# Spreading the value-weight scaling and its power-of-two group scale over several attention periods and over the first gather loop

A Trainium2 kernel in raw Bass, reviewed for correctness before it was run.

## The reference

~~~python
import numpy as np
import jax
import jax.numpy as jnp
def _softmax(x, axis=-1):
    return jax.nn.softmax(x, axis=axis)
def _gelu(x):
    return jax.nn.gelu(x, approximate=True)
def _silu(x):
    return jax.nn.silu(x)
def _sigmoid(x):
    return jax.nn.sigmoid(x)
def _layernorm(x, axis=-1, eps=1e-05):
    m = jnp.mean(x, axis=axis, keepdims=True)
    v = jnp.var(x, axis=axis, keepdims=True)
    return (x - m) / jnp.sqrt(v + eps)
def _scatter_add(tgt, idx, src, axis=0):
    return tgt.at[idx].add(src)
def _segment_sum(src, seg, n):
    return jax.ops.segment_sum(src, seg, n)
kernel_name = 'mk_macaron_d1_jaxref_r8_72c62c'
def setup_inputs(seed: int=0):
    np.random.seed(seed)
    _w = jnp.asarray
    def _L0_attn_setup():
        import jax, jax.numpy as jnp
        import numpy as np
        BLOCK = 32
        NUM_HEADS = 16
        HEAD_DIM = 128
        FP4_GRID = jnp.array([0.0, 0.5, 1.0, 1.5, 2.0, 3.0, 4.0, 6.0], dtype=jnp.float32)
        def quantize_to_mxfp4(w, block_size=BLOCK):
            D, F = w.shape
            blocks = w.reshape(D // block_size, block_size, F)
            amax = jnp.max(jnp.abs(blocks), axis=1)
            e = jnp.floor(jnp.log2(jnp.maximum(amax, 1e-12) / 6.0))
            scale = jnp.exp2(e)
            v = blocks / scale[:, None, :]
            idx = jnp.argmin(jnp.abs(jnp.abs(v)[..., None] - FP4_GRID), axis=-1)
            codes = jnp.sign(v) * FP4_GRID[idx]
            return (codes.reshape(D, F).astype(jnp.float32), scale.astype(jnp.float32))
        def _mxfp4_matmul(x, codes, scales, block_size=BLOCK):
            w = codes * jnp.repeat(scales, block_size, axis=0)
            return x @ w
        key = jax.random.key(seed)
        ks = jax.random.split(key, 9)
        B, S, D = (2, 256, 256)
        feat = NUM_HEADS * HEAD_DIM
        x = jax.random.normal(ks[0], (B, S, D), dtype=jnp.float32)
        def make_w(k, din, dout):
            w = jax.random.normal(k, (din, dout), dtype=jnp.float32) * (1.0 / np.sqrt(din))
            return quantize_to_mxfp4(w, BLOCK)
        wq_codes, wq_scales = make_w(ks[1], D, feat)
        wk_codes, wk_scales = make_w(ks[2], D, feat)
        wv_codes, wv_scales = make_w(ks[3], D, feat)
        wo_codes, wo_scales = make_w(ks[4], feat, D)
        bq = jnp.zeros((feat,), jnp.float32)
        bk = jnp.zeros((feat,), jnp.float32)
        bv = jnp.zeros((feat,), jnp.float32)
        bo = jnp.zeros((D,), jnp.float32)
        return {'x': x, 'wq_codes': wq_codes, 'wq_scales': wq_scales, 'bq': bq, 'wk_codes': wk_codes, 'wk_scales': wk_scales, 'bk': bk, 'wv_codes': wv_codes, 'wv_scales': wv_scales, 'bv': bv, 'wo_codes': wo_codes, 'wo_scales': wo_scales, 'bo': bo}
    _L0_attn_in = _L0_attn_setup()
    def _L0_ffn_setup():
        import jax, jax.numpy as jnp
        import numpy as np
        B, S, D = (2, 256, 256)
        E, TOP_K = (16, 2)
        F_EXP, F_SH = (128, 256)
        def _reference_tuple_inner(hidden_states, router_w, gate_w, up_w, down_w, shared_gate_w, shared_up_w, shared_down_w):
            b, s, d = hidden_states.shape
            flat = hidden_states.reshape(-1, d)
            T = flat.shape[0]
            router_logits = flat @ router_w.T
            probs = jax.nn.softmax(router_logits, axis=-1)
            topk_w, topk_idx = jax.lax.top_k(probs, TOP_K)
            topk_w = topk_w / jnp.sum(topk_w, axis=-1, keepdims=True)
            shared = jax.nn.silu(flat @ shared_gate_w) * (flat @ shared_up_w) @ shared_down_w
            flat_idx = topk_idx.reshape(-1)
            flat_w = topk_w.reshape(-1)
            token_ids = jnp.repeat(jnp.arange(T), TOP_K)
            order = jnp.argsort(flat_idx)
            sorted_tok = token_ids[order]
            sorted_w = flat_w[order]
            group_sizes = jnp.bincount(flat_idx, length=E).astype(jnp.int32)
            xs = flat[sorted_tok]
            g = jax.lax.ragged_dot(xs, gate_w, group_sizes)
            u = jax.lax.ragged_dot(xs, up_w, group_sizes)
            h = jax.nn.silu(g) * u
            dn = jax.lax.ragged_dot(h, down_w, group_sizes)
            routed = jnp.zeros_like(flat).at[sorted_tok].add(sorted_w[:, None] * dn)
            output = (shared + routed).reshape(b, s, d)
            return (output, router_logits)
        key = jax.random.key(seed)
        ks = jax.random.split(key, 8)
        scale = 0.02
        return {'hidden_states': jax.random.normal(ks[0], (B, S, D), jnp.float32), 'router_w': jax.random.normal(ks[1], (E, D), jnp.float32) * scale, 'gate_w': jax.random.normal(ks[2], (E, D, F_EXP), jnp.float32) * scale, 'up_w': jax.random.normal(ks[3], (E, D, F_EXP), jnp.float32) * scale, 'down_w': jax.random.normal(ks[4], (E, F_EXP, D), jnp.float32) * scale, 'shared_gate_w': jax.random.normal(ks[5], (D, F_SH), jnp.float32) * scale, 'shared_up_w': jax.random.normal(ks[6], (D, F_SH), jnp.float32) * scale, 'shared_down_w': jax.random.normal(ks[7], (F_SH, D), jnp.float32) * scale}
    _L0_ffn_in = _L0_ffn_setup()
    _d = {'L0_attn_x': _L0_attn_in['x'], 'L0_attn_wq_codes': _L0_attn_in['wq_codes'], 'L0_attn_wq_scales': _L0_attn_in['wq_scales'], 'L0_attn_bq': _L0_attn_in['bq'], 'L0_attn_wk_codes': _L0_attn_in['wk_codes'], 'L0_attn_wk_scales': _L0_attn_in['wk_scales'], 'L0_attn_bk': _L0_attn_in['bk'], 'L0_attn_wv_codes': _L0_attn_in['wv_codes'], 'L0_attn_wv_scales': _L0_attn_in['wv_scales'], 'L0_attn_bv': _L0_attn_in['bv'], 'L0_attn_wo_codes': _L0_attn_in['wo_codes'], 'L0_attn_wo_scales': _L0_attn_in['wo_scales'], 'L0_attn_bo': _L0_attn_in['bo'], 'L0_ffn_router_w': _L0_ffn_in['router_w'], 'L0_ffn_gate_w': _L0_ffn_in['gate_w'], 'L0_ffn_up_w': _L0_ffn_in['up_w'], 'L0_ffn_down_w': _L0_ffn_in['down_w'], 'L0_ffn_shared_gate_w': _L0_ffn_in['shared_gate_w'], 'L0_ffn_shared_up_w': _L0_ffn_in['shared_up_w'], 'L0_ffn_shared_down_w': _L0_ffn_in['shared_down_w']}
    _x0 = _d['L0_attn_x']
    _d['L0_attn_x'] = jax.random.normal(jax.random.fold_in(jax.random.key(seed), 1), (4, 512, 256), dtype=_x0.dtype)
    del _x0
    return _d
def reference(L0_attn_x, L0_attn_wq_codes, L0_attn_wq_scales, L0_attn_bq, L0_attn_wk_codes, L0_attn_wk_scales, L0_attn_bk, L0_attn_wv_codes, L0_attn_wv_scales, L0_attn_bv, L0_attn_wo_codes, L0_attn_wo_scales, L0_attn_bo, L0_ffn_router_w, L0_ffn_gate_w, L0_ffn_up_w, L0_ffn_down_w, L0_ffn_shared_gate_w, L0_ffn_shared_up_w, L0_ffn_shared_down_w):
    def _L0_attn_ref(x, wq_codes, wq_scales, bq, wk_codes, wk_scales, bk, wv_codes, wv_scales, bv, wo_codes, wo_scales, bo):
        import jax, jax.numpy as jnp
        import numpy as np
        BLOCK = 32
        NUM_HEADS = 16
        HEAD_DIM = 128
        FP4_GRID = jnp.array([0.0, 0.5, 1.0, 1.5, 2.0, 3.0, 4.0, 6.0], dtype=jnp.float32)
        def quantize_to_mxfp4(w, block_size=BLOCK):
            D, F = w.shape
            blocks = w.reshape(D // block_size, block_size, F)
            amax = jnp.max(jnp.abs(blocks), axis=1)
            e = jnp.floor(jnp.log2(jnp.maximum(amax, 1e-12) / 6.0))
            scale = jnp.exp2(e)
            v = blocks / scale[:, None, :]
            idx = jnp.argmin(jnp.abs(jnp.abs(v)[..., None] - FP4_GRID), axis=-1)
            codes = jnp.sign(v) * FP4_GRID[idx]
            return (codes.reshape(D, F).astype(jnp.float32), scale.astype(jnp.float32))
        def _mxfp4_matmul(x, codes, scales, block_size=BLOCK):
            w = codes * jnp.repeat(scales, block_size, axis=0)
            return x @ w
        B, S, D = x.shape
        q = _mxfp4_matmul(x, wq_codes, wq_scales) + bq
        k = _mxfp4_matmul(x, wk_codes, wk_scales) + bk
        v = _mxfp4_matmul(x, wv_codes, wv_scales) + bv
        q = q.reshape(B, S, NUM_HEADS, HEAD_DIM)
        k = k.reshape(B, S, NUM_HEADS, HEAD_DIM)
        v = v.reshape(B, S, NUM_HEADS, HEAD_DIM)
        scores = jnp.einsum('bqhd,bkhd->bhqk', q, k) / jnp.sqrt(jnp.float32(HEAD_DIM))
        attn = jax.nn.softmax(scores, axis=-1)
        out = jnp.einsum('bhqk,bkhd->bqhd', attn, v).reshape(B, S, NUM_HEADS * HEAD_DIM)
        return _mxfp4_matmul(out, wo_codes, wo_scales) + bo
    def _L0_ffn_ref(hidden_states, router_w, gate_w, up_w, down_w, shared_gate_w, shared_up_w, shared_down_w):
        import jax, jax.numpy as jnp
        import numpy as np
        B, S, D = (2, 256, 256)
        E, TOP_K = (16, 2)
        F_EXP, F_SH = (128, 256)
        def _reference_tuple_inner(hidden_states, router_w, gate_w, up_w, down_w, shared_gate_w, shared_up_w, shared_down_w):
            b, s, d = hidden_states.shape
            flat = hidden_states.reshape(-1, d)
            T = flat.shape[0]
            router_logits = flat @ router_w.T
            probs = jax.nn.softmax(router_logits, axis=-1)
            topk_w, topk_idx = jax.lax.top_k(probs, TOP_K)
            topk_w = topk_w / jnp.sum(topk_w, axis=-1, keepdims=True)
            shared = jax.nn.silu(flat @ shared_gate_w) * (flat @ shared_up_w) @ shared_down_w
            flat_idx = topk_idx.reshape(-1)
            flat_w = topk_w.reshape(-1)
            token_ids = jnp.repeat(jnp.arange(T), TOP_K)
            order = jnp.argsort(flat_idx)
            sorted_tok = token_ids[order]
            sorted_w = flat_w[order]
            group_sizes = jnp.bincount(flat_idx, length=E).astype(jnp.int32)
            xs = flat[sorted_tok]
            g = jax.lax.ragged_dot(xs, gate_w, group_sizes)
            u = jax.lax.ragged_dot(xs, up_w, group_sizes)
            h = jax.nn.silu(g) * u
            dn = jax.lax.ragged_dot(h, down_w, group_sizes)
            routed = jnp.zeros_like(flat).at[sorted_tok].add(sorted_w[:, None] * dn)
            output = (shared + routed).reshape(b, s, d)
            return (output, router_logits)
        return _reference_tuple_inner(hidden_states, router_w, gate_w, up_w, down_w, shared_gate_w, shared_up_w, shared_down_w)[0]
    x = L0_attn_x
    x = x + 0.5 * _L0_ffn_ref(_layernorm(x, axis=-1), L0_ffn_router_w, L0_ffn_gate_w, L0_ffn_up_w, L0_ffn_down_w, L0_ffn_shared_gate_w, L0_ffn_shared_up_w, L0_ffn_shared_down_w)
    x = x + _L0_attn_ref(_layernorm(x, axis=-1), L0_attn_wq_codes, L0_attn_wq_scales, L0_attn_bq, L0_attn_wk_codes, L0_attn_wk_scales, L0_attn_bk, L0_attn_wv_codes, L0_attn_wv_scales, L0_attn_bv, L0_attn_wo_codes, L0_attn_wo_scales, L0_attn_bo)
    x = x + 0.5 * _L0_ffn_ref(_layernorm(x, axis=-1), L0_ffn_router_w, L0_ffn_gate_w, L0_ffn_up_w, L0_ffn_down_w, L0_ffn_shared_gate_w, L0_ffn_shared_up_w, L0_ffn_shared_down_w)
    return x
_drawn_inputs = setup_inputs
def setup_inputs(seed=0):
    import zlib
    import numpy as np
    out = dict(_drawn_inputs(seed))
    spreads = {'L0_attn_bq': (0.0, 0.8),
     'L0_attn_bk': (0.0, 0.8),
     'L0_attn_bv': (0.0, 0.1),
     'L0_attn_bo': (0.0, 0.1)}
    factors = {'L0_attn_wq_scales': 4.059,
     'L0_attn_wk_scales': 4.066,
     'L0_attn_wv_scales': 3.757,
     'L0_ffn_router_w': 7.428,
     'L0_ffn_gate_w': 6.953,
     'L0_ffn_up_w': 6.878,
     'L0_ffn_down_w': 6.869,
     'L0_ffn_shared_gate_w': 3.429,
     'L0_ffn_shared_up_w': 3.391,
     'L0_ffn_shared_down_w': 3.392}
    for name, (base, spread) in spreads.items():
        noise = np.random.default_rng([zlib.crc32(name.encode()), seed]).standard_normal(out[name].shape)
        drawn = base * np.exp(spread * noise) if base else spread * noise
        out[name] = jnp.asarray(drawn.astype(out[name].dtype))
    for name, factor in factors.items():
        out[name] = (out[name] * factor).astype(out[name].dtype)
    return out
~~~

## The kernel before

This version passed the check below.

Parts that the change does not touch are left out, as marked.

~~~python
from contextlib import ExitStack
import concourse.bass as bass
from concourse import mybir
P = 128
F32 = mybir.dt.float32
F32R = mybir.dt.float32r
BF16 = mybir.dt.bfloat16
F16 = mybir.dt.float16
I32 = mybir.dt.int32
U32 = mybir.dt.uint32
ALU = mybir.AluOpType
ACT = mybir.ActivationFunctionType
AX_X = mybir.AxisListType.X
SP_ENGINE = mybir.EngineType.SP
PE_ENGINE = mybir.EngineType.PE
POOL_ENGINE = mybir.EngineType.Pool
B, S, D = 4, 512, 256
NTOK = B * S
NT = NTOK // P
KT = D // P
H, HD = 16, 128
QB = S // P
NE, TOPK, FE, FS = 16, 2, 128, 256
HG = 4
NG = H // HG
UNITS = B * H
LN_EPS = 1e-5
ROOT_SEED = float(0x5F3759DF)
SM_SCALE = float(HD) ** -0.5
P_SCALE = 2.0 ** 15
RUNS = 3
SEG = RUNS * NE
REGION = NTOK + P
SPARE = NE * REGION
XROWS = SPARE + P
FILL = P * NE // P
NR = 48
NPAIR = NR // 2
W_SH = KT * 2 * FS + (FS // P) * D
W_EX = KT * 2 * FE + D
CH = W_EX
SH_CHUNKS = W_SH // CH
NCHUNK = SH_CHUNKS + NE
STAGES = 4
RESULTS = 3
EARLY = (1, 2)
FIRST_PRE = 3
SECOND_PRE = 9
PART = 2 * HD
PARTS_G = 4 * HG
C_ID, C_IOTA, C_S = 0, 128, 144
C_T = C_S + SEG + 1
C_FILL = C_T + 2
C_ROW = C_FILL + 2
WORDS = NR // 4
C_NEED = C_ROW + NPAIR + WORDS
C_N = C_NEED + NPAIR
GROUPS = (1, 3) + 5 * (4,)
FIRST_RUN = 4
assert ((QB - 1) * S * TOPK - NE * (P - 1)) / P > 2 * FIRST_RUN - 1
MOST = 20
assert ((QB - 1) * S * TOPK + NE * (P - 1)) // P <= 2 * MOST
BLANKS = -(-(NR - 2 * FIRST_RUN) * P // REGION)
SMALLEST = 1e-30
EXPONENT = 23
UP = 127 + 11 + 63
DOWN = 254 - UP - 15
COMBINE_AT = {21: (0, 1, 2), 22: (3, 4, 5), 23: (6, 7)}
SLOW_FROM = 9
O_XT = 0
O_SH = O_XT + 2 * KT * NTOK
O_Z = O_SH + 2 * W_SH
O_SMALL = O_Z + NE * 2 * W_EX
O_T1 = O_Z + 25600
FREE = 8192
O_V = O_Z + FREE + 2 * 2 * KT * HG * HD
R_WORDS = O_SMALL + 3072
Y_WORDS = NT * D
O_PM = Y_WORDS
O_RAW = O_PM + QB * S
WORK = O_RAW + 3 * CH
def wait(eng, sem, value):
    if value > 0:
        eng.wait_ge(sem, value)
class Carver:
    def __init__(self, tensor, start=0):
# ... lines 87 to 104 left out
SEMAPHORES = (
# ... lines 106 to 113 left out
    "r_hhi r_hlo r_dn r_ev comb0 comb1 out "
    "wprep q k v s o y q_hi q_lo k_hi k_lo v_hi v_lo max exp sums rsum p_a p_b peak_out peak_in total alpha o_hi o_lo y_add sh_out sh_in"
).split()
def build(nc, t):
    with ExitStack() as ctx:
        def sb(name, shape, dt=F32):
            return ctx.enter_context(nc.sbuf_tensor(name, shape, dt))
        m = Views()
        m.X = sb("X", [P, NT, D])
        with nc.sbuf_tensor("under_sh", [P, O_SH], F32), \
             nc.sbuf_tensor("turned0", [P, 2, 2, 2, QB, P], F16) as turned0, \
             nc.sbuf_tensor("under_v", [P, O_V - O_SH - QB * S], F32), \
             nc.sbuf_tensor("V", [P, 2, 2, QB, HG * HD], F16) as m.V, \
             nc.sbuf_tensor("under_1", [P, O_T1 - O_V - 2 * QB * HG * HD], F32), \
             nc.sbuf_tensor("turned1", [P, 2, 2, 2, QB, P], F16) as turned1:
            m.turned = (turned0, turned1)
        R = sb("R", [P, R_WORDS], F32R)
# ... lines 131 to 161 left out
        m.bank = [ctx.enter_context(nc.psum_tensor(f"bank{i}", [P, 512], F32)) for i in range(8)]
        m.xs_dram = [nc.dram_tensor(f"xs_dram{f}", (XROWS, D), F32, kind="Internal").ap() for f in range(2)]
        m.xs_words = [xs.rearrange("n (d w) -> (n d) w", w=1) for xs in m.xs_dram]
        m.y_tiles = nc.dram_tensor("y_tiles", (NR * P, D), F32, kind="Internal").ap()
        m.peak_dram = nc.dram_tensor("peak_dram", (NG, P), F32, kind="Internal").ap()
        m.sh_dram = nc.dram_tensor("sh_dram", (P, 2 * W_SH), F32, kind="Internal").ap()
        m.w_dram = nc.dram_tensor("w_dram", (NE, P, 2 * W_EX), F32, kind="Internal").ap()
# ... lines 169 to 205 left out
        m.begin, m.shift, m.own, m.skipped = c.cut(SEG + 1), c.cut(SEG), c.cut(NE), c.cut(QB)
        m.alpha = m.own[:, 0:2 * NG].rearrange("p (g n) -> p g n", g=NG)
        assert CH <= 4 * D
        m.sg_first = Pw[:, 4 * D:4 * D + 2 * S].rearrange("p (j n) -> p j n", j=2)
# ... lines 210 to 217 left out
        m.hT2 = m.xT[:, :, :, 0:S].rearrange("p l j n -> p j l n")
        m.raw = Rw[:, 0:2 * 4 * PART].rearrange("p (c b n) -> p c b n", c=2, b=4)
        m.peaks = m.raw[:, 1, 0, :]
        m.peak = m.raw[:, 1, 1, 0:4]
        s = {}
        def sem(name):
            s[name] = ctx.enter_context(nc.semaphore(name if len(name) > 2 else f"a_{name}"))
# ... lines 225 to 237 left out
        def _(sp):
            sync_program(nc, sp, t, m, s)
        @block.gpsimd
        def _(pool):
            pool_program(nc, pool, m, s)
# ... lines 243 to 251 left out
XS_F = 32 * (NR // NT)
PUT_F = 16 * (NPAIR // RESULTS)
STORE_AT = 11
PART_AT = {13: 0, 15: 1, 17: 2, 19: 3}
COUNT = (2 * QB * NE, 2 * QB * NE + NT * NE)
TABLE = (COUNT[1], COUNT[1] + NPAIR + WORDS)
def chunk_place(m, c):
    if c < SH_CHUNKS:
        return [m.Wsh[:, l, c * CH:(c + 1) * CH] for l in range(2)]
    return [m.We[:, c - SH_CHUNKS, l, :] for l in range(2)]
def shared_banks(f, step):
    return (6, 0) if f == 0 and step < EARLY[0] else (0, 6)
def gate_bank(f, k):
    return {(1, 6): 2, (1, 7): 4}.get((f, k), 4 + k % 2)
def up_bank(f, k):
    return {(1, 6): 3, (1, 7): 0}.get((f, k), shared_banks(f, k // 2)[0] + k % 2)
def down_bank(f, step, i):
    return (5, 1)[i] if (f, step) == (1, 3) else shared_banks(f, step)[1] + i
def shared_place(m, f, k):
    if k < 2 * EARLY[f]:
        return m.sg_first[:, k % 2].rearrange("p (i d) -> p i d", i=2)
    return m.sg_later[:, k % 2]
def turned_h(m, f, step):
    return m.hT2 if (f, step) in ((1, 1), (1, 3)) else m.hT
LANDING = {(0, 0): 0, (0, 2): 2, (0, 3): 3, (1, 0): 0, (1, 1): 1}
def landing(m, f, b, k, i):
    if (f, b) in LANDING:
        q, half = LANDING[f, b], i % 2
        at = q * S + half * D
        return m.xT[:, k, i // 2, at:at + D].bitcast(F32)
    if (f, b) == (1, B - 1):
        return m.yx[:, k, i, :]
    return m.yb[:, 0, k, i, :]
def s_bank(m, qb):
    return m.bank[2 + qb]
def halves(a):
    return a.rearrange("p (i d) -> p i d", i=2)
def batch_of(u):
    return (u // HG) % B
def group_of(u):
    return u // (HG * B)
LATE = {2: ("Ta", 1, 0), 3: ("V", 4), 4: ("V", 6), 6: ("Ta", 2, 0), 7: ("V", 8), 8: ("V", 10),
        10: ("Ta", 3, 0), 11: ("V", 12), 12: ("V", 14),
        55: ("V", 58), 56: ("T1", 0, 0), 57: ("L1", 0), 58: ("V", 61), 59: ("V", 63), 60: ("T1", 1, 0),
        61: ("L1", 1), 63: ("T1", 2, 0)}
END = {2: ("Ta", 1, 1), 3: ("V", 5), 4: ("V", 7), 6: ("Ta", 2, 1), 7: ("V", 9), 8: ("V", 11),
       10: ("Ta", 3, 1), 11: ("V", 13), 12: ("V", 15)}
END.update({t: ("V", t + 3) for t in range(13, 53)})
END.update({53: ("V", 56), 54: ("V", 57), 55: ("V", 59), 56: ("T1", 0, 1), 57: ("V", 60), 58: ("V", 62),
            59: ("R1", 0), 60: ("T1", 1, 1), 62: ("R1", 1), 63: ("T1", 2, 1)})
PERIODS = UNITS + 2
COMBINE = {2: (2, 0), 3: (2, 1), 6: (3, 0), 7: (3, 1)}
STATS = {0: ("a", 1), 4: ("a", 2), 8: ("a", 3), 54: ("1", 0), 58: ("1", 1)}
STATS_END = {61: ("1", 2)}
CHOOSE = {57: 0, 61: 1}
CHOSEN = {59: 0, 62: 1}
RSTD = {u + 1: x for u, x in list(STATS.items()) + list(STATS_END.items())}
def weight_work():
    work = {1: [("o", 0, 0)], 2: [("o", 0, 1)], 3: [("o", 0, 2)], 4: [("o", 0, 3)]}
    for g in range(1, NG):
        first = 16 * g
        for hh in range(HG):
            at = 4 + hh // 2 if g == 1 else first - 8 + hh // 2
            work.setdefault(at, []).append(("v", g, hh))
        for hh in range(HG):
            work.setdefault(first - HG + hh, []).extend([("q", g, hh), ("k", g, hh)])
        for hh in range(HG):
            work.setdefault(first + max(0, hh - 1), []).append(("o", g, hh))
    return work
WEIGHTS_AT = weight_work()
FETCH_LAST = {1: (0, 1, 2), 2: (3, 4, 5), 3: (6, 7)}
BIAS_O = {18: (0,), 19: (1, 2), 20: (3,)}
PRESPLIT = {21: 0, 22: 1, 23: 2, 26: 3, 27: 4, 33: 5, 34: 6, 35: 7, 36: 8, 37: 9, 38: 10, 39: 11, 42: 12, 43: 13,
            49: 14, 50: 15}
assert sorted(PRESPLIT.values()) == list(range(NE))
EXPERT_AT = {30: 0, 31: 1, 41: 2, 45: 3, 46: 4, 52: 5, 60: 6, 61: 7, 62: 8}
EMPTY_FROM = 3
SCALED = {6: 1, 26: 2, 42: 3}
def part_of(kind, g, hh):
    return g * PARTS_G + {"v": hh, "q": HG + 2 * hh, "k": HG + 2 * hh + 1, "o": 3 * HG + hh}[kind]
def whole_block(m, u, l, kb):
    return m.turned[u % 2][:, :, :, l, kb, :].rearrange("p h q n -> p (h q) n")
def sync_program(nc, sp, t, m, s):
    def x_load(q):
        sp.dma_start(m.X[:, QB * q:QB * q + QB, :], t["x"][q * S:(q + 1) * S, :]
                     .rearrange("(p t) d -> p t d", p=P)).then_inc(m.x_in[q], 16)
    def chunk(c):
        wait(sp, s["w_lo"], c - STAGES + 1)
        sp.dma_start(m.stg[c % STAGES], t["ffn_w"][:, c * CH:(c + 1) * CH]).then_inc(m.staged[c % STAGES], 16)
    x_load(0)
    x_load(1)
    sp.dma_start(m.cst[:], t["consts"]).then_inc(s["cst_in"], 16)
    sp.dma_start(m.rwT[:], t["router"].rearrange("p (k e) -> p k e", k=KT)).then_inc(s["rw_in"], 16)
    x_load(2)
    sp.dma_start(m.tri_one, t["tri_one"]).then_inc(s["cst_in"], 16)
    chunk(0)
    x_load(3)
    chunk(1)
    chunk(2)
    sp.dma_start(m.bias[:], t["attn_bias"].rearrange("p (a h) -> p a h", a=3)).then_inc(s["b_in"], 16)
    sp.dma_start(m.xs_dram[0][SPARE:XROWS, :], t["empty"][:, 0:D]).then_inc(s["empty"], 16)
    def empty_spare():
        sp.dma_start(m.xs_dram[1][SPARE:XROWS, :], t["empty"][:, 0:D]).then_inc(s["empty"], 16)
    def flip(u, half):
        sp.wait_ge(s["p_a"], QB * u + 2 * half + 2)
        sp.wait_ge(s["p_b"], QB * u + 2 * half + 2)
        wait(sp, s["o"], u - 1)
        sp.dma_start_transpose(m.turned[u % 2][:, half].rearrange("p q l b n -> p (q l b) n"),
                               m.planes[:, 2 * half:2 * half + 2].rearrange("p q l n -> p (q l n)"))\
            .then_inc(m.flipped[half], 16)
    def store(f, p):
        sp.wait_ge(s["r_ev"], NPAIR * f + p + 1)
        if f == 0 and p == FIRST_RUN:
            sp.wait_ge(s["blank"], 16 * BLANKS)
        sp.dma_start(m.y_tiles[2 * p * P:(2 * p + 2) * P, :].rearrange("(j p) d -> p j d", p=P),
                     m.dnb[:, p % RESULTS].rearrange("p (j d) -> p j d", j=2)).then_inc(m.put[p % RESULTS], 16)
    def part(n):
        b = n % 4
        wait(sp, s["wprep"], n - 3)
        sp.dma_start(m.raw[:, :, b, :], t["parts"][n].rearrange("p (c n) -> p c n", c=2)).then_inc(m.raw_in[b], 16)
    def tile_loads(f):
        sp.wait_ge(s[f"toff{f}"], 1)
        sp.wait_ge(s["scat0"], 16 * TOPK * (NT - QB) * (f + 1))
        done = 0
        for group in GROUPS:
            if done == FIRST_RUN:
                sp.wait_ge(s["scat_3"], 16 * TOPK * QB * (f + 1))
                sp.wait_ge(s["empty"], 32 if f else 16)
                sp.wait_ge(s[f"fill{f}"], 16)
            _, words = nc.values_load_multi_w_load_instructions(
# ... lines 382 to 418 left out
    for u in range(UNITS):
# ... lines 420 to 423 left out
        for kind, g, hh in WEIGHTS_AT.get(u + 1, ()):
            part(part_of(kind, g, hh))
        if u == 11:
            sp.wait_ge(s["comb0"], B)
# ... lines 428 to 433 left out
        if u in EXPERT_AT:
            e = EXPERT_AT[u]
            sp.wait_ge(s["pre_out"], 16 * (e + 1))
            if e >= 5:
                sp.wait_ge(s["v"], 48 if e == 5 else 64)
            if e == 8:
                sp.wait_ge(s["o"], UNITS - 4)
# ... lines 441 to 467 left out
def pool_program(nc, pool, m, s):
    rows_of = lambda q: m.rows[:, QB * q:QB * q + QB, :]
    def to_experts(f, q, k):
        for i in range(QB):
            n = QB * q + i
            nc.gpsimd.indirect_dma_start(
                out=m.xs_dram[f], out_offset=bass.IndirectOffsetOnAxis(ap=m.pos[:, k, n:n + 1], axis=0),
                in_=rows_of(q)[:, i, :], in_offset=None).then_inc(s["scat0" if q < QB - 1 else "scat_3"], 16)
    def fetch(f, b, j):
        k, i = j // QB, j % QB
        n = QB * b + i
        nc.gpsimd.indirect_dma_start(
            out=landing(m, f, b, k, i), out_offset=None, in_=m.y_tiles,
            in_offset=bass.IndirectOffsetOnAxis(ap=m.gpos[:, k, n:n + 1], axis=0))\
            .then_inc((m.y_first, m.y_in)[k][b], 16)
    def stored(f, b):
        if b == 0:
            pool.wait_ge(s["need"], f + 1)
        _, counts = nc.values_load_multi_w_load_instructions(
            m.need[0:1, RESULTS * b:RESULTS * (b + 1)], engines=[POOL_ENGINE], min_val=16, max_val=PUT_F * (f + 1))
        for sem, n in zip(m.put, counts):
            pool.wait_ge(sem, n)
            pool.sem_inc(s["there"], 1)
        pool.wait_ge(s["gpos"], TOPK * B * f + TOPK * (b + 1))
    pool.wait_ge(s["cst_in"], 32)
    for q in range(QB):
        pool.wait_ge(s["xn_act0"], QB * (q + 1) - 2)
        pool.wait_ge(s["xn_dve0"], 2)
        pool.wait_ge(s["pos0"], q + 1)
        to_experts(0, q, 0)
        to_experts(0, q, 1)
    pool.wait_ge(s["behind"], 1)
    pool.wait_ge(s["xt_hi0"], KT * QB)
    nc.gpsimd.indirect_dma_start(
        out=m.xs_words[0], out_offset=bass.IndirectOffsetOnAxis(ap=m.fill[:, 0:1], axis=0),
        in_=m.any_rows[0], in_offset=None).then_inc(s["fill0"], 16)
    st = Steps(pool, s["pool_steps"])
    pool.wait_ge(s["b_in"], 16)
    nc.gpsimd.tensor_scalar(m.bias[:, 0, :], m.bias[:, 0, :], SM_SCALE, None, ALU.mult).then_inc(s["bias"], 1)
    nc.gpsimd.tensor_scalar(m.bias[:, 2, :], m.bias[:, 2, :], P_SCALE, None, ALU.mult).then_inc(s["bias"], 1)
    values = [("v", 0, i) for i in range(HG)]
    others = [(a, 0, i) for i in range(HG) for a in "qk"]
    def scaled(kind, g, hh):
        n = part_of(kind, g, hh)
        pool.wait_ge(m.raw_in[n % 4], 16 * (n // 4 + 1))
        codes, scales = m.raw[:, 0, n % 4, :], m.raw[:, 1, n % 4, :]
        if kind == "q":
            st.link(nc.gpsimd.tensor_scalar(scales, scales, SM_SCALE, None, ALU.mult))
        st.link(nc.gpsimd.tensor_tensor(codes, codes, scales, ALU.mult))
    def fold(a, n):
        while n > 1:
            n //= 2
            st.link(nc.gpsimd.tensor_tensor(a[:, 0:n], a[:, 0:n], a[:, n:2 * n], ALU.add))
    def group_scale(g):
        squares, one_head = m.peaks, m.raw[:, 1, 2, :]
        for i in range(HG):
            codes = m.raw[:, 0, part_of("v", g, i) % 4, :]
            st.link(nc.gpsimd.tensor_tensor(one_head if i else squares, codes, codes, ALU.mult))
            if i:
                st.link(nc.gpsimd.tensor_tensor(squares, squares, one_head, ALU.add))
        fold(squares, KT * HD)
        nc.gpsimd.dma_start(m.peak_dram[g:g + 1, :].rearrange("a p -> p a"), squares[:, 0:1])\
            .then_inc(s["peak_out"], 16)
        pool.wait_ge(s["peak_out"], 16 * (g + 1))
        nc.gpsimd.dma_start(squares[:, 0:P], m.peak_dram[g:g + 1, :].broadcast_to([P, P])).then_inc(s["peak_in"], 16)
        pool.wait_ge(s["peak_in"], 16 * (g + 1))
        fold(squares, P)
        nc.gpsimd.tensor_scalar(m.peak[:, 0:1], squares[:, 0:1], SMALLEST, None, ALU.add).then_inc(s["total"], 1)
        pool.wait_ge(s["alpha"], 2 * g + 2)
        heads = m.bias[:, 2, HG * g:HG * g + HG]
        st.link(nc.gpsimd.tensor_scalar(heads, heads, m.alpha[:, g, 0:1], None, ALU.mult))
    def halved(kind, g, hh):
        codes = m.raw[:, 0, part_of(kind, g, hh) % 4, :]
        if kind == "v":
            st.link(nc.gpsimd.tensor_scalar(codes, codes, m.alpha[:, g, 0:1], None, ALU.mult))
            wait(pool, s["v"], 16 * g - 16)
            hi, lo = (m.Wv[:, g % 2, l, :, hh * HD:(hh + 1) * HD] for l in range(2))
            src = codes.rearrange("p (k n) -> p k n", k=KT)
        else:
            hi, lo = (m.Wh[:, hh, "qko".index(kind), l, :] for l in range(2))
            src = codes
            if g > 0:
                pool.wait_ge(s["y" if kind == "o" else kind], 16 * g - 3 + hh)
        st.link(nc.gpsimd.tensor_copy(hi, src))
        nc.gpsimd.tensor_tensor(lo, src, hi.bitcast(F32), ALU.subtract).then_inc(s["wprep"], 1)
    def weights(kind, g, hh):
        scaled(kind, g, hh)
        halved(kind, g, hh)
    def value_weights(g, hh):
        scaled("v", g, hh)
        if hh == HG - 1:
            group_scale(g)
            for i in range(HG):
                halved("v", g, i)
    def turned(u):
        for half in range(2):
            pool.wait_ge(m.flipped[half], 16 * (u + 1))
    def presplit(e):
        pool.wait_ge(s["pre_in"], 16 * (e + 1))
        wait(pool, s["pre_out"], 16 * e)
        src = m.pre_raw[:, e % 2, :]
        hi, lo = (m.pre_w[:, l, :].bitcast(F32R) for l in range(2))
        nc.gpsimd.tensor_copy(hi, src).then_inc(s["pre_mul"], 1)
        pool.wait_ge(s["pre_mul"], 2 * e + 1)
        nc.gpsimd.tensor_tensor(lo, src, m.pre_w[:, 0, :], ALU.subtract).then_inc(s["pre_mul"], 1)
    pool.wait_ge(s["blank"], 16 * BLANKS)
    stored(0, 0)
    pool.wait_ge(s["gu"], 2)
    for j in range(TOPK * QB):
        pool.wait_ge(s["r_ev"], SLOW_FROM + j)
        fetch(0, 0, j)
    for value in values:
        scaled(*value)
    group_scale(0)
    pool.wait_ge(s["r_dn"], NPAIR)
    halved(*values[0])
    stored(0, 1)
    pool.wait_ge(s["r_xt"], MOST)
    for j in range(TOPK * QB):
        fetch(0, 1, j)
        if j < HG - 1:
            halved(*values[j + 1])
        else:
            weights(*others[j - HG + 1])
    stored(0, 2)
    pool.wait_ge(s["gu"], 6)
    for j in range(TOPK * QB):
        fetch(0, 2, j)
        if j < HG - 1:
            weights(*others[HG + 1 + j])
    def normalize(q):
        pool.wait_ge(s["rstd1"], q + 1)
        for i in range(QB * q, QB * q + QB):
            nc.gpsimd.tensor_scalar(m.rows[:, i, :], m.X[:, i, :], m.mv[:, i, 0:1], m.rstd[:, 0, i:i + 1],
                                    ALU.subtract, ALU.mult).then_inc(s["xn_pool1"], 1)
        pool.wait_ge(s["xn_pool1"], QB * (q + 1))
    rank = m.rk_sb.rearrange("p (t e) -> p t e", e=NE).unsqueeze(1).broadcast_to([P, TOPK, QB, NE])
    def positions(q):
        g, hot = nc.gpsimd, m.hot[:, q % 2]
        pool.wait_ge(s["rk_sb"], q + 1)
        st.link(g.tensor_tensor(hot, hot, rank, ALU.mult))
        for n in (8, 4, 2, 1):
            st.link(g.tensor_tensor(hot[:, :, :, 0:n], hot[:, :, :, 0:n], hot[:, :, :, n:2 * n], ALU.add))
        g.tensor_copy(m.pos[:, :, QB * q:QB * q + QB], hot[:, :, :, 0]).then_inc(s["posp"], 1)
    def place(q, k, i):
        n = QB * q + i
        nc.gpsimd.indirect_dma_start(
            out=m.xs_dram[1], out_offset=bass.IndirectOffsetOnAxis(ap=m.pos[:, k, n:n + 1], axis=0),
            in_=rows_of(q)[:, i, :], in_offset=None).then_inc(s["scat0" if q < QB - 1 else "scat_3"], 16)
    def scatters(q, js):
        for j in js:
            place(q, j // QB, j % QB)
    for t in range(1, UNITS + 1):
        turned(t - 1)
        for kind, g, hh in WEIGHTS_AT.get(t, ()):
            if kind == "v":
                value_weights(g, hh)
            else:
                weights(kind, g, hh)
        if t == 1:
            stored(0, 3)
            pool.wait_ge(s["gu"], 8)
        for j in FETCH_LAST.get(t, ()):
            fetch(0, 3, j)
        for b in BIAS_O.get(t, ()):
            if b == 0:
                pool.wait_ge(s["bo_in"], 16)
            pool.wait_ge(s["y_add"], B)
            xb = m.X[:, QB * b:QB * b + QB, :]
            nc.gpsimd.tensor_tensor(xb, xb, m.bo.unsqueeze(1).broadcast_to([P, QB, D]), ALU.add).then_inc(s["bo"], 1)
        if t in PRESPLIT:
            presplit(PRESPLIT[t])
        if t == 55:
            pool.wait_ge(s["pre_out"], 16 * NE)
            pool.wait_ge(s["bo"], B)
            normalize(0)
        if t == 59:
            normalize(1)
        if t == 60:
            positions(0)
            pool.wait_ge(s["posp"], 1)
            scatters(0, range(2))
        if t == 61:
            scatters(0, range(2, 6))
        if t == 62:
            normalize(2)
            scatters(0, range(6, 8))
        if t == 63:
            positions(1)
            pool.wait_ge(s["posp"], 2)
            scatters(1, range(3))
    scatters(1, range(3, 8))
    pool.wait_ge(s["pos1"], 1)
    to_experts(1, 2, 0)
    to_experts(1, 2, 1)
    pool.wait_ge(s["pos1"], 2)
    pool.wait_ge(s["xn_act1"], 2)
# ... lines 665 to 668 left out
    pool.wait_ge(s["e_in"], 16 * NE)
    nc.gpsimd.indirect_dma_start(
        out=m.xs_words[1], out_offset=bass.IndirectOffsetOnAxis(ap=m.fill[:, 0:1], axis=0),
        in_=m.any_rows[1], in_offset=None).then_inc(s["fill1"], 16)
# ... lines 673 to 692 left out
def act_program(nc, act, t, m, s):
# ... lines 694 to 724 left out
    def shared_hi(f, k):
        act.wait_ge(s["h"], 2 * QB * f + k + 1)
        if (f, k // 2) == (1, 3):
            act.wait_ge(s["comb1"], 2)
            act.wait_ge(s["dn"], 2 * QB + 4)
        else:
            wait(act, s["dn"], 2 * QB * f + 2 * (k // 2))
        nc.scalar.activation(halves(turned_h(m, f, k // 2)[:, k % 2, 0, :]), shared_place(m, f, k), ACT.Copy).then_inc(s["h_hi"], 1)
# ... lines 733 to 825 left out
    def exp_(u, qb):
        act.wait_ge(s["max"], 4 * u + (qb + 1))
        wait(act, s["rsum"], 2 * (u - 1) + qb // 2 + 1)
        nc.scalar.activation(s_bank(m, qb)[:], s_bank(m, qb)[:], ACT.Exp, bias=m.mx[:, qb:qb + 1], scale=1.0,
                             accum_out=m.sm[:, qb:qb + 1]).then_inc(s["exp"], 1)
    def scaled(u, half):
        done = 4 * u + 2 * half + 2
        pair = slice(2 * half, 2 * half + 2)
# ... lines 834 to 846 left out
    def extra(event, bk):
        kind, *at = event
        if kind == "V":
            v_hi(*at, bk)
        elif kind in ("Ta", "T1"):
            xt_hi(kind[1], *at, bk)
        elif kind == "L1":
            act.wait_ge(s["lg1"], at[0] + 1)
            wait(act, s["l_read1"], at[0])
            nc.scalar.activation(m.lg_sb, bank[bk][:, 0:2 * QB * NE], ACT.Copy).then_inc(s["lg_sb"], 1)
        else:
            act.wait_ge(s["rank1"], at[0] + 1)
            wait(act, s["posp"], at[0])
# ... lines 860 to 866 left out
    exp_(0, 1)
    scaled(0, 0)
    p_a(0, 0)
    p_a(0, 1)
    exp_(0, 2)
    exp_(0, 3)
    scaled(0, 1)
    qk_hi(1, m.qT, "q", 1, 0)
    p_a(0, 2)
# ... lines 876 to 879 left out
    for u in range(1, PERIODS):
# ... lines 881 to 887 left out
        if u < UNITS:
            exp_(u, 0)
            exp_(u, 1)
            scaled(u, 0)
        if u in RSTD:
            rstd(*RSTD[u])
# ... lines 894 to 898 left out
        if u < UNITS:
            exp_(u, 2)
            exp_(u, 3)
            scaled(u, 1)
        if u + 1 < UNITS:
            qk_hi(0, m.kT, "k", u + 1, 1)
# ... lines 905 to 927 left out
def dve_program(nc, dve, m, s):
# ... lines 929 to 943 left out
    def variance(ph, q):
        v_.tensor_scalar(m.ln[:, q % 2, 0, :], m.mv[:, QB * q:QB * q + QB, 1], LN_EPS, None, ALU.add)\
            .then_inc(s[f"ve{ph}"], 1)
    lnact = [0]
    def rstd(ph, q):
# ... lines 949 to 954 left out
        st.link(v_.tensor_tensor(b, a, r0, ALU.mult))
        st.link(v_.scalar_tensor_tensor(out=m.rstd[:, 0, tiles], in0=b, scalar=1.5, in1=r0, op0=ALU.add, op1=ALU.mult))
        v_.scalar_tensor_tensor(out=m.rstd[:, 1, tiles], in0=m.mv[:, tiles, 0], scalar=-1.0,
                                in1=m.rstd[:, 0, tiles], op0=ALU.mult, op1=ALU.mult).then_inc(s[f"rstd{ph}"], 1)
    def rstd_step(u, step):
        if u not in RSTD:
            return
        ph, q = RSTD[u]
        ve, r0, a, b = (m.ln[:, q % 2, i, :] for i in range(4))
        tiles = slice(QB * q, QB * q + QB)
        if step == 0:
            lnact[0] += 2
            dve.wait_ge(s["lnact"], lnact[0])
            st.did(v_.scalar_tensor_tensor(out=a, in0=ve, scalar=-0.5, in1=r0, op0=ALU.mult, op1=ALU.mult))
        elif step == 1:
            st.settle()
            st.did(v_.tensor_tensor(b, a, r0, ALU.mult))
        elif step == 2:
            st.settle()
            st.did(v_.scalar_tensor_tensor(out=m.rstd[:, 0, tiles], in0=b, scalar=1.5, in1=r0, op0=ALU.add, op1=ALU.mult))
        else:
            st.settle()
            v_.scalar_tensor_tensor(out=m.rstd[:, 1, tiles], in0=m.mv[:, tiles, 0], scalar=-1.0,
                                    in1=m.rstd[:, 0, tiles], op0=ALU.mult, op1=ALU.mult).then_inc(s[f"rstd{ph}"], 1)
    def root(ph, q):
        ve, r0, a, b = (m.ln[:, q % 2, i, :] for i in range(4))
        tiles = slice(QB * q, QB * q + QB)
        st.link(v_.tensor_scalar(ve, m.mv[:, tiles, 1], LN_EPS, None, ALU.add))
        st.link(v_.tensor_scalar(a.bitcast(I32), ve.bitcast(I32), 1, None, ALU.logical_shift_right))
        st.link(v_.tensor_scalar(r0.bitcast(I32), a.bitcast(I32), -1.0, ROOT_SEED, ALU.mult, ALU.add))
        for new in (r0, r0, m.rstd[:, 0, tiles]):
            st.link(v_.scalar_tensor_tensor(out=a, in0=ve, scalar=-0.5, in1=r0, op0=ALU.mult, op1=ALU.mult))
            st.link(v_.tensor_tensor(b, a, r0, ALU.mult))
            st.link(v_.scalar_tensor_tensor(out=new, in0=b, scalar=1.5, in1=r0, op0=ALU.add, op1=ALU.mult))
        v_.scalar_tensor_tensor(out=m.rstd[:, 1, tiles], in0=m.mv[:, tiles, 0], scalar=-1.0,
                                in1=m.rstd[:, 0, tiles], op0=ALU.mult, op1=ALU.mult).then_inc(s[f"rstd{ph}"], 1)
# ... lines 991 to 1010 left out
    def best_two(f, q, L):
        if f == 1 and q < 2:
            dve.wait_ge(s["lg_sb"], q + 1)
        else:
            dve.wait_ge(s[f"lg{f}"], q + 1)
        v_.reduce_sum(m.lg[:], L.rearrange("p t l e -> p t e l"), AX_X).then_inc(s[f"l_read{f}"], 1)
# ... lines 1017 to 1019 left out
    def marked(f, q):
# ... lines 1021 to 1029 left out
        st.link(v_.tensor_tensor(hot, iota, best, ALU.is_equal))
        v_.tensor_tensor(m.A[:, 1 + QB * q:1 + QB * q + QB, :], hot[:, 0], hot[:, 1], ALU.add)\
            .then_inc(s[f"hot{f}"], 1)
    def positions(f, q, rank):
# ... lines 1034 to 1050 left out
    def behind():
        st.link(v_.scalar_tensor_tensor(out=m.own, in0=m.iota, scalar=c1[:, C_FILL:C_FILL + 1],
                                        in1=count[:, QB - 1, :], op0=ALU.is_equal, op1=ALU.mult))
        st.link(v_.reduce_sum(m.tt[:, 0:1], m.own, AX_X))
        v_.tensor_scalar(m.fill[:], m.tt[:, 0:1], c1[:, C_FILL + 1:C_FILL + 2], float(D), ALU.add, ALU.mult)\
            .then_inc(s["behind"], 1)
    def shifts():
# ... lines 1058 to 1065 left out
    def needs(f):
# ... lines 1067 to 1071 left out
        st.settle()
        st.link(v_.tensor_tensor(count, count, base.unsqueeze(1).broadcast_to([P, B, NE]), ALU.add))
        ends = flat[:, 0:B * SEG].rearrange("p (b n) -> p b n", b=B)
        st.link(v_.tensor_tensor(flat[:, 0:B * SEG].rearrange("p (b r e) -> p b r e", b=B, r=RUNS),
# ... lines 1076 to 1083 left out
        st.link(v_.reduce_sum(stores, flat[:, 0:B * NPAIR].rearrange("p (n j) -> p n j", n=B * RESULTS), AX_X))
        v_.tensor_scalar(m.need[:], stores[0:1, :], 16.0, float(PUT_F * f), ALU.mult, ALU.add).then_inc(s["need"], 1)
    def in_tiles(f, k, q):
        tokens = slice(QB * q, QB * q + QB)
        if f == 0:
            dve.wait_ge(s["pos0"], QB)
        else:
            dve.wait_ge(s["posp"], 2)
            dve.wait_ge(s["pos1"], 2)
# ... lines 1093 to 1097 left out
        st.link(v_.reduce_sum(m.skipped, over, AX_X))
        v_.tensor_tensor(m.gpos[:, k, tokens], m.pos[:, k, tokens], m.skipped, ALU.add).then_inc(s["gpos"], 1)
    def tables(f):
        past, off = m.tt[:, 0:1], m.tt[:, 1:2]
        st.did(v_.tensor_copy(m.upto[:, 0], count[:, 2]))
        st.link(v_.tensor_scalar(m.upto[:, 1:3], count[:, 2:4], float(P - 1), None, ALU.add))
        st.link(v_.tensor_scalar(m.upto, m.upto, 7, None, ALU.logical_shift_right))
        st.did(v_.scalar_tensor_tensor(out=by_run(m.begin[:, 0:SEG])[:, 1:RUNS], in0=m.upto[:, 0:RUNS - 1], scalar=float(P),
                                       in1=base.unsqueeze(1).broadcast_to([P, RUNS - 1, NE]), op0=ALU.mult, op1=ALU.add))
        st.did(v_.tensor_copy(length[:, 0:NE], m.upto[:, 0]))
        st.link(v_.tensor_tensor(by_run(length)[:, 1:RUNS], m.upto[:, 1:RUNS], m.upto[:, 0:RUNS - 1], ALU.subtract))
        st.did(v_.tensor_tensor_scan(cum, m.one[:, 0:SEG], length, 0.0, ALU.mult, ALU.add))
        st.link(v_.tensor_tensor(ahead, m.begin[:, 1:SEG + 1], m.begin[:, 0:SEG], ALU.subtract))
        st.link(v_.scalar_tensor_tensor(out=ahead, in0=length, scalar=float(-P), in1=ahead, op0=ALU.mult, op1=ALU.add))
        st.link(v_.tensor_scalar(m.shift, cum, c1[:, C_T:C_T + 1], None, ALU.is_le))
        st.did(v_.reduce_sum(past, m.shift, AX_X))
        st.link(v_.tensor_tensor(ahead, m.shift, ahead, ALU.mult))
        st.link(v_.reduce_sum(m.tt[:, 3:4], ahead, AX_X))
        v_.tensor_scalar(off, m.tt[:, 3:4], c1[:, C_T + 1:C_T + 2], float(SPARE), ALU.add, ALU.min)\
            .then_inc(s["tt"], 1)
    def tables_row(f):
# ... lines 1119 to 1122 left out
    def choice_weights(f):
        e2, a = m.dl[:, 1, :], m.dl[:, 2, :]
        dve.wait_ge(s["e2"], f + 1)
        st.link(v_.tensor_scalar(a, e2, 2.0, 2.0, ALU.mult, ALU.add))
        st.link(v_.reciprocal(m.wt[:, 0, :], a))
        st.link(v_.tensor_tensor(m.wt[:, 1, :], m.wt[:, 0, :], e2, ALU.mult))
# ... lines 1129 to 1135 left out
    def shared_lo(f, k):
        j, sg = k % 2, shared_place(m, f, k)
        dve.wait_ge(s["h_hi"], 2 * QB * f + k + 1)
        v_.tensor_tensor(halves(turned_h(m, f, k // 2)[:, j, 1, :]), sg, halves(turned_h(m, f, k // 2)[:, j, 0, :].bitcast(F32)), ALU.subtract)\
            .then_inc(s["h_lo"], 1)
    def shared_add(f, step):
        for i in range(2):
            dve.wait_ge(s["dn"], 2 * QB * f + 2 * step + i + 1)
            x2 = X[:, QB * step + 2 * i:QB * step + 2 * i + 2, :].rearrange("p t d -> p (t d)")
            v_.scalar_tensor_tensor(out=x2, in0=bank[down_bank(f, step, i)][:], scalar=0.5, in1=x2, op0=ALU.mult, op1=ALU.add)\
                .then_inc(s["x_add"], 1)
    def tiles(f):
# ... lines 1148 to 1179 left out
    def scale_of(g):
        power, unit = m.peak[:, 1:2].bitcast(I32), 2.0 ** EXPONENT
        dve.wait_ge(s["total"], g + 1)
        st.link(v_.tensor_scalar(power, m.peak[:, 0:1].bitcast(I32), EXPONENT, None, ALU.logical_shift_right))
        st.link(v_.tensor_scalar(power, power, 1.0, None, ALU.add))
        st.link(v_.tensor_scalar(power, power, 1, None, ALU.logical_shift_right))
        v_.tensor_scalar(m.alpha[:, g, 0:1].bitcast(I32), power, -unit, UP * unit, ALU.mult, ALU.add)\
            .then_inc(s["alpha"], 1)
        v_.tensor_scalar(m.alpha[:, g, 1:2].bitcast(I32), power, unit, DOWN * unit, ALU.mult, ALU.add)\
            .then_inc(s["alpha"], 1)
    def combine_block(f, b, k, i):
# ... lines 1191 to 1196 left out
        ins = v_.scalar_tensor_tensor(out=X[:, n, :], in0=landing(m, f, b, k, i), scalar=m.wt[:, k, n:n + 1],
                                      in1=X[:, n, :], op0=ALU.mult, op1=ALU.add)
        if f == 1 and k == 1 and i % 2 == 1:
            ins.then_inc(s["comb1"], 1)
# ... lines 1201 to 1216 left out
    CNT = te3(bank[2][:, COUNT[0]:COUNT[1]])
# ... lines 1218 to 1474 left out
    shared_add(1, 3)
def product(nc, out, pairs, first=True):
    n = len(pairs)
    for i, (ah, al, bh, bl) in enumerate(pairs):
# ... lines 1479 to 1482 left out
def pe_program(nc, pe, m, s):
# ... lines 1484 to 1526 left out
    def gate_up(f, k):
# ... lines 1528 to 1536 left out
        last.then_inc(s["gu"], 1)
    def down(f, step):
        pe.wait_ge(s["h_lo"], 2 * QB * f + step * 2 + 2)
        h_ = turned_h(m, f, step)
        for i in range(2):
            if (f, step) != (1, 3):
                wait(pe, s["x_add"], 2 * QB * f + 2 * (step - 1) + i + 1)
            for qb in (2 * i, 2 * i + 1):
                tok = slice(qb * P, (qb + 1) * P)
# ... lines 1546 to 1612 left out
    CNT = bank[2][:, COUNT[0]:COUNT[1]]
    def first(q):
        pe.wait_ge(s["xn_act0"], QB * (q + 1) - 2)
        pe.wait_ge(s["xn_dve0"], 2)
# ... lines 1617 to 1694 left out
    def out_proj(u):
        hh = u % HG
        pe.wait_ge(s["wprep"], part_of("o", group_of(u), hh) + 1)
        pe.wait_ge(s["o_lo"], u + 1)
        if hh == 0:
# ... lines 1700 to 1736 left out
    def prepared(u):
        pe.wait_ge(s["wprep"], part_of("k", group_of(u), u % HG) + 1)
        if group_of(u) == 0:
            pe.wait_ge(s["xt_loa"], KT * (batch_of(u) + 1))
# ... lines 1741 to 1839 left out
def kernel(**inputs):
# ... lines 1841 to 1877 left out
    t = {k: nc.dram_tensor(f"in_{k}", v.shape, _mybir.dt.from_np(v.dtype), kind="ExternalInput").ap()
         for k, v in arrays.items()}
    t["out"] = nc.dram_tensor("out_x", (NTOK, D), _mybir.dt.float32, kind="ExternalOutput").ap()
# ... lines 1881 to 1884 left out
~~~

## The change

The pool engine used to prepare a group's four value-weight heads and their common scale in one burst that included a DRAM round trip. The change cuts that burst into steps: scale and square two heads, do the other two, send the sums out, read them back, fold the total, and later scale the bias and split the heads. The steps run one per attention period for groups 1 to 3; for group 0 the scaling and squaring run between the first eight gathers. The round trip and the DVE's scale computation then hide behind other work.

~~~diff
--- before.py
+++ after.py
@@ -305,14 +305,16 @@
 STATS_END = {61: ("1", 2)}
 CHOOSE = {57: 0, 61: 1}
 CHOSEN = {59: 0, 62: 1}
 RSTD = {u + 1: x for u, x in list(STATS.items()) + list(STATS_END.items())}
+def value_start(g):
+    return 4 if g == 1 else HG * B * g - 11
 def weight_work():
     work = {1: [("o", 0, 0)], 2: [("o", 0, 1)], 3: [("o", 0, 2)], 4: [("o", 0, 3)]}
     for g in range(1, NG):
         first = 16 * g
         for hh in range(HG):
-            at = 4 + hh // 2 if g == 1 else first - 8 + hh // 2
+            at = value_start(g) + hh // 2
             work.setdefault(at, []).append(("v", g, hh))
         for hh in range(HG):
             work.setdefault(first - HG + hh, []).extend([("q", g, hh), ("k", g, hh)])
         for hh in range(HG):
@@ -325,9 +327,10 @@
             49: 14, 50: 15}
 assert sorted(PRESPLIT.values()) == list(range(NE))
 EXPERT_AT = {30: 0, 31: 1, 41: 2, 45: 3, 46: 4, 52: 5, 60: 6, 61: 7, 62: 8}
 EMPTY_FROM = 3
-SCALED = {6: 1, 26: 2, 42: 3}
+VALUE_STEPS = {value_start(g) + step: (g, step) for g in range(1, NG) for step in (0, 1, 2, 3, 5, 6)}
+SCALED = {value_start(g) + 4: g for g in range(1, NG)}
 def part_of(kind, g, hh):
     return g * PARTS_G + {"v": hh, "q": HG + 2 * hh, "k": HG + 2 * hh + 1, "o": 3 * HG + hh}[kind]
 def whole_block(m, u, l, kb):
     return m.turned[u % 2][:, :, :, l, kb, :].rearrange("p h q n -> p (h q) n")
@@ -517,23 +520,26 @@
     def fold(a, n):
         while n > 1:
             n //= 2
             st.link(nc.gpsimd.tensor_tensor(a[:, 0:n], a[:, 0:n], a[:, n:2 * n], ALU.add))
-    def group_scale(g):
-        squares, one_head = m.peaks, m.raw[:, 1, 2, :]
-        for i in range(HG):
-            codes = m.raw[:, 0, part_of("v", g, i) % 4, :]
-            st.link(nc.gpsimd.tensor_tensor(one_head if i else squares, codes, codes, ALU.mult))
-            if i:
-                st.link(nc.gpsimd.tensor_tensor(squares, squares, one_head, ALU.add))
+    squares, one_head = m.peaks, m.raw[:, 1, 2, :]
+    def squared(g, i):
+        codes = m.raw[:, 0, part_of("v", g, i) % 4, :]
+        st.link(nc.gpsimd.tensor_tensor(one_head if i else squares, codes, codes, ALU.mult))
+        if i:
+            st.link(nc.gpsimd.tensor_tensor(squares, squares, one_head, ALU.add))
+    def sums_out(g):
         fold(squares, KT * HD)
         nc.gpsimd.dma_start(m.peak_dram[g:g + 1, :].rearrange("a p -> p a"), squares[:, 0:1])\
             .then_inc(s["peak_out"], 16)
+    def sums_in(g):
         pool.wait_ge(s["peak_out"], 16 * (g + 1))
         nc.gpsimd.dma_start(squares[:, 0:P], m.peak_dram[g:g + 1, :].broadcast_to([P, P])).then_inc(s["peak_in"], 16)
+    def total(g):
         pool.wait_ge(s["peak_in"], 16 * (g + 1))
         fold(squares, P)
         nc.gpsimd.tensor_scalar(m.peak[:, 0:1], squares[:, 0:1], SMALLEST, None, ALU.add).then_inc(s["total"], 1)
+    def scaled_bias(g):
         pool.wait_ge(s["alpha"], 2 * g + 2)
         heads = m.bias[:, 2, HG * g:HG * g + HG]
         st.link(nc.gpsimd.tensor_scalar(heads, heads, m.alpha[:, g, 0:1], None, ALU.mult))
     def halved(kind, g, hh):
@@ -552,13 +558,24 @@
         nc.gpsimd.tensor_tensor(lo, src, hi.bitcast(F32), ALU.subtract).then_inc(s["wprep"], 1)
     def weights(kind, g, hh):
         scaled(kind, g, hh)
         halved(kind, g, hh)
-    def value_weights(g, hh):
-        scaled("v", g, hh)
-        if hh == HG - 1:
-            group_scale(g)
-            for i in range(HG):
+    def value_step(g, step):
+        if step < 2:
+            for i in (2 * step, 2 * step + 1):
+                scaled("v", g, i)
+            for i in (2 * step, 2 * step + 1):
+                squared(g, i)
+            if step == 1:
+                sums_out(g)
+        elif step == 2:
+            sums_in(g)
+        elif step == 3:
+            total(g)
+        else:
+            if step == 5:
+                scaled_bias(g)
+            for i in (2 * step - 10, 2 * step - 9):
                 halved("v", g, i)
     def turned(u):
         for half in range(2):
             pool.wait_ge(m.flipped[half], 16 * (u + 1))
@@ -575,11 +592,25 @@
     pool.wait_ge(s["gu"], 2)
     for j in range(TOPK * QB):
         pool.wait_ge(s["r_ev"], SLOW_FROM + j)
         fetch(0, 0, j)
-    for value in values:
-        scaled(*value)
-    group_scale(0)
+        if j == 3:
+            scaled(*values[0])
+            scaled(*values[1])
+        if j == 4:
+            squared(0, 0)
+            squared(0, 1)
+        if j == 5:
+            scaled(*values[2])
+            scaled(*values[3])
+        if j == 6:
+            squared(0, 2)
+            squared(0, 3)
+        if j == 7:
+            sums_out(0)
+    sums_in(0)
+    total(0)
+    scaled_bias(0)
     pool.wait_ge(s["r_dn"], NPAIR)
     halved(*values[0])
     stored(0, 1)
     pool.wait_ge(s["r_xt"], MOST)
@@ -618,12 +649,12 @@
         for j in js:
             place(q, j // QB, j % QB)
     for t in range(1, UNITS + 1):
         turned(t - 1)
+        if t in VALUE_STEPS:
+            value_step(*VALUE_STEPS[t])
         for kind, g, hh in WEIGHTS_AT.get(t, ()):
-            if kind == "v":
-                value_weights(g, hh)
-            else:
+            if kind != "v":
                 weights(kind, g, hh)
         if t == 1:
             stored(0, 3)
             pool.wait_ge(s["gu"], 8)
~~~

## The check

The check is the build for the chip, then a run in the instruction-level simulator with its race detector on. The run must end, and the outputs must be finite and agree with the reference within bounds. The ways it can end:

A. it passes
B. a data race: two accesses to the same memory (SBUF, PSUM or DRAM) that nothing orders, a PSUM bank conflict among them
C. a semaphore race: a wait that different increments can meet, or an increment or clear that is not ordered with a wait and can change what the wait sees
D. deadlock or hang: instructions wait on each other for ever, whether the build finds the cycle, the simulator stops, or the run times out
E. NaN or inf turns up in an output or on the way
F. wrong values: finite, but they differ from the reference by more than the check allows
G. a read of memory that was never written or still holds another tile's data, or an access out of bounds
H. the build refuses the kernel: no space, an operand or instruction that the hardware rules do not allow, or a check of the builder such as low-precision accumulation
I. the chip stops the program with an error

## The review, before the run

**Scratch inside the staging ring (least trusted).** The staging buffer is `m.raw[:, c, b, :]`, with codes at c=0, scales at c=1 and b = n % 4. The scratch lies inside it:
- `m.peaks = m.raw[:, 1, 0, :]` is the scale slot of b=0.
- `m.peak` lies in the scale slot of b=1.
- `one_head = m.raw[:, 1, 2, :]` is the scale slot of b=2.

The old `group_scale` ran only after all four `scaled("v", ...)` calls, so every scale slot was dead by then. Now `squared(g, 1)` runs before `scaled("v", g, 2)`. It executes `tensor_tensor(one_head if i else squares, codes, codes, ALU.mult)` and reads the result back, all in the slot where head 2's scales land.

*Group 0.* Pool calls `squared(0, 1)` at j == 4 and `scaled(*values[2])` at j == 5.
- Part 2 is loaded under `PART_AT = {13: 0, 15: 1, 17: 2, 19: 3}` by `sp.dma_start(m.raw[:, :, b, :], ...)`. Its only ring guard is `wait(sp, s["wprep"], n - 3)`, which for n = 2 is no wait at all.
- By the time of `squared(0, 1)`, pool has waited on `r_ev` ≥ 13 and on `raw_in[0]` and `raw_in[1]`. It has not waited on `raw_in[2]`.
- SP reaches part 2 through evacuation progress, and nothing shown makes that progress depend on these pool steps. The `st.link` steps count on pool's own `pool_steps`.

So the load and pool's accesses are unordered in both directions. If the load lands first, head 2's scales become head 1's squares. If it lands during the squares, the sum is corrupted. If it lands later, the values survive but the pair is still unordered.

*Groups 1 to 3.* The same flaw recurs. At t=4, step 0 works on parts 16 and 17. Part 18 goes to b=2 and needs `wprep` ≥ 15, which was met at t=3. SP issues it at u=4, and none of the waits shown there follow pool's t=4 squares. For g=2, part 34 needs `wprep` ≥ 31, which was already met by t=18.

The Trainium skill ("DMA: Bandwidth & Descriptors") says a DMA's data is known to have landed only once its full completion semaphore has arrived. Pool takes that wait for b=2 only one step later.

**Rest of the ring.** `squares` in b=0 lives from step 0 to step 3. The next load there for g=1 is part 20, which needs `wprep` ≥ 17, so head 0 must be split first. `peak` in b=1 is protected the same way by part 21 and `wprep` ≥ 18. In step 1, `one_head` is reused only after heads 2 and 3 are scaled, which is safe.

**Counts and order.** At t=4 the value step now precedes `("o", 0, 3)`, but it does not increment `wprep`, so part 15 still completes before 16 to 19. Step 5 halves heads 0 and 1 and step 6 halves heads 2 and 3 (`2 * step - 10`). The last splits come at t = 10, 27 and 43, before the q/k work at 12, 28 and 44.

**Deadlock.** `total` runs at t = 7, 24, 40. `SCALED` places the DVE at 8, 25, 41, and pool waits for `alpha` at 9, 26, 42. In group 0, parts 0 to 3 arrive at pairs 13 to 19. Of the gathers that the combines at 21 to 23 need, the later ones now also wait on those parts. No cycle is visible.

**Other buffers.** `Wv[:, g % 2]` is still guarded by `wait(pool, s["v"], 16 * g - 16)`. The `peak_dram` round trip keeps its `peak_out` and `peak_in` waits. Shapes, dtypes and arithmetic are unchanged.

**Outcome.** The race detector should report the unordered `one_head` slot in group 0, before any output is compared. Wrong values would be next if it did not.

Chances: A 5%, B 81%, C 1%, D 3%, E 1%, F 7%, G 1%, H 1%, I 0%.

Forecast: B

## The result

The version failed with a data race.

~~~text
RaceCondition: Single-core race (core 0)
WRITE(work) without proper synchronization with prior op READ(work) which is Pool instruction #156, but this WRITE is only synchronized with Pool instructions through #149. The current op is SDMA packets on HWDGE queue of SP (qSPDynamicHW) engines 0,1,2,3,4,5,6,7,8,9,10,11,12,13,14,15 (#129 on engine 0).
Prior Instruction I-2548 :  PL TensorTensor wait:S[pool_steps]>=65 out=[dt.float32@work_set+7168:[[8448, 128], [1, 256]]] in=[dt.float32@work_set+7168:[[8448, 128], [1, 256]], dt.float32@work_set+7680:[[8448, 128], [1, 256]]] op=AluOpType.add  update:S[pool_steps]++1
Current Instruction I-742 :  SP DMACopy wait:S[wprep]>=15 out=[dt.float32@work_set+6656:[[8448, 128], [1024, 2], [1, 256]]] in=[dt.float32@in_parts_set+1179648:[[256, 256], [1, 1], [1, 256]]] queue=qSPDynamicHW mode=Copy oob_is_err=True cce_op=AluOpType.bypass single_packet=False ant_dge_precooked=False  update:S[raw_in2]+=16
~~~

## The repair

A later version passed the same check. Against the failing version:

~~~diff
--- before.py
+++ after.py
@@ -515,19 +515,19 @@
         pool.wait_ge(m.raw_in[n % 4], 16 * (n // 4 + 1))
         codes, scales = m.raw[:, 0, n % 4, :], m.raw[:, 1, n % 4, :]
         if kind == "q":
             st.link(nc.gpsimd.tensor_scalar(scales, scales, SM_SCALE, None, ALU.mult))
         st.link(nc.gpsimd.tensor_tensor(codes, codes, scales, ALU.mult))
     def fold(a, n):
         while n > 1:
             n //= 2
             st.link(nc.gpsimd.tensor_tensor(a[:, 0:n], a[:, 0:n], a[:, n:2 * n], ALU.add))
-    squares, one_head = m.peaks, m.raw[:, 1, 2, :]
+    squares, one_head = m.peaks, m.raw[:, 1, 1, :]
     def squared(g, i):
         codes = m.raw[:, 0, part_of("v", g, i) % 4, :]
         st.link(nc.gpsimd.tensor_tensor(one_head if i else squares, codes, codes, ALU.mult))
         if i:
             st.link(nc.gpsimd.tensor_tensor(squares, squares, one_head, ALU.add))
     def sums_out(g):
         fold(squares, KT * HD)
         nc.gpsimd.dma_start(m.peak_dram[g:g + 1, :].rearrange("a p -> p a"), squares[:, 0:1])\
             .then_inc(s["peak_out"], 16)
~~~

## Why

**The fault.** The change hoists the scratch and lets it be used earlier. `squares, one_head = m.peaks, m.raw[:, 1, 2, :]` keeps `one_head` in the scale half of staging slot 2. `value_step` at step 0 now runs `squared(g, 1)` before `scaled("v", g, 2)`. The scales of head 2 arrive in that same slot. Before the change, all four `scaled` calls came first, each waiting on its `raw_in`, so slot 2's scales were already consumed.

**Reading the message.**
- `in_parts_set+1179648` is 18 × 65536, and the access pattern covers 65536 words, so this is part 18: `part_of("v", 1, 2)`, slot 18 % 4 = 2.
- `work_set+6656` with a step of 1024 covers the codes at 6656 and the scales at 7680. 7168 is `squares` and 7680 is `one_head`.
- The printed wait `S[wprep]>=15` is `wait(sp, s["wprep"], n - 3)` for n = 18.

**Which Pool instruction.** The links on `pool_steps` can be counted.
- Group 0's scaling, squares, two folds and bias take 4 + 7 + 8 + 7 + 1 = 27.
- The four `halved` value heads take two each, making 35.
- The q and k heads take 4 × (3 + 2), making 55.
- The `o` heads at t = 1, 2, 3 take two each, making 61.
- At t = 4 the two `scaled` calls reach 63, `squared(1, 0)` reaches 64, and the multiply of `squared(1, 1)` reaches 65.

The next instruction, waiting for 65, is `st.link(nc.gpsimd.tensor_tensor(squares, squares, one_head, ALU.add))`. That is the reported read.

**Why nothing orders them.** `wprep` ≥ 15 means that part 14, slot 2's previous tenant, has been split; this is `("o", 0, 2)` at t = 3. SP requests part 18 at u = 4, through `WEIGHTS_AT.get(u + 1, ())`. The ring's wait covers the previous tenant only, and Pool's t = 4 squares come after it. From that split to the add, the listing gives two fetches at t = 3 and five instructions at t = 4. That matches the distance from #149 to #156, if each fetch counts as one.

**The repair.** Its one line moves `one_head` to `m.raw[:, 1, 1, :]`.
- Slot 1's scales belong to head 1. `scaled("v", g, 1)` has waited for them and used them before `squared(g, 1)` writes there, in group 0 as well.
- The next load into slot 1 is part 16g + 5, which needs `wprep` ≥ 16g + 2. That is reached only after `halved("v", g, 1)`, later than every square.
- The new place overlaps `m.peak`, but `total` writes `m.peak` only after the last square, so their uses do not meet.

This cures the race by using memory that the existing wait protects; it does not merely silence the checker. No line of the repair is unrelated. Keeping slot 2 and squaring only after all four heads are scaled should also work (not run).

**Not settled.** The report names group 1. Whether group 0's part 2 was also unordered with `squared(0, 1)` depends on SP lines left out, and no message mentions it. Both of group 0's accesses come before the reported pair in their engines' program order, and the run did not report them, which suggests that some wait orders them. The message shows one pair, so it says nothing about groups 2 and 3. In the reported pair the load came after the read, so the message shows no wrong value.

## On a chip

Yes, it could: the Trainium skill ("Trainium Architecture — The Big Picture") calls unsynchronised concurrent access to the same memory a real hazard. If part 18 lands before the squaring, head 2's scales are replaced by squares and its value weights come out wrong; if it lands between the multiply and the add, the sum for the group scale is wrong. How often a chip would show either is not run.

## The review in hindsight

The forecast was right, and so was the cause. What decided it was asking who else owns the bytes of `one_head = m.raw[:, 1, 2, :]` once `squared(g, 1)` runs ahead of `scaled("v", g, 2)`, then testing the ring's wait with numbers: "Part 18 goes to b=2 and needs `wprep` ≥ 15, which was met at t=3." The tool printed that very load and that very wait.

The flaw is in the placing. The review put group 0 first and closed with "The race detector should report the unordered `one_head` slot in group 0". The run reported group 1. Its group 0 argument rested on waits that could be seen, while the SP lines that issue parts 0 to 3 are left out; calling the pair unordered "in both directions" was more than the text supported. For group 1 the guard, the slot and the period could all be counted from printed lines, so that instance deserved the lead.

## What to carry to other kernels

When a burst of work is split into steps, list every scratch view that aliases a staging buffer and ask again at each step whether that slot's next load has already arrived and been consumed. A ring's wait protects the previous tenant only until it is retired; scratch put there after that point, before the next load has been waited for and used, is not protected by it. Check that the slot's data has already been waited for and used, and that its next load waits for an increment that can come only after the scratch's last use.
